# A change to a kernel

A Trainium2 kernel in raw Bass. Each change is traced through the code before it is run; then its result is given, and at the end why.

## The inputs

From the reference program:

~~~python
kernel_name = 'mk_metaformer_d2_conv_nchw1024_r4_d5f992'
~~~

The reference program's inputs, by name, type and shape:

~~~text
x: float32 [4, 256, 24, 24]
L0_conv_global_token: float32 [1, 1, 64]
L0_conv_in_proj_w: float32 [256, 64]
L0_conv_conv_w: float32 [128, 4]
L0_conv_conv_b: float32 [128]
L0_conv_x_proj_w: float32 [36, 128]
L0_conv_dt_proj_w: float32 [128, 4]
L0_conv_dt_proj_b: float32 [128]
L0_conv_A_log: float32 [128, 16]
L0_conv_D: float32 [128]
L0_conv_out_proj_w: float32 [64, 128]
L0_ffn_gate_w: float32 [8, 256]
L0_ffn_w1: float32 [8, 1024, 256]
L0_ffn_w2: float32 [8, 256, 1024]
L1_conv_global_token: float32 [1, 1, 64]
L1_conv_in_proj_w: float32 [256, 64]
L1_conv_conv_w: float32 [128, 4]
L1_conv_conv_b: float32 [128]
L1_conv_x_proj_w: float32 [36, 128]
L1_conv_dt_proj_w: float32 [128, 4]
L1_conv_dt_proj_b: float32 [128]
L1_conv_A_log: float32 [128, 16]
L1_conv_D: float32 [128]
L1_conv_out_proj_w: float32 [64, 128]
L1_ffn_gate_w: float32 [8, 256]
L1_ffn_w13_weight: float32 [8, 1024, 256]
L1_ffn_w2_weight: float32 [8, 256, 512]
~~~

## The kernel

This version passes the check below. Parts that the changes do not touch are left out, as marked.

~~~python
from contextlib import ExitStack, contextmanager
import concourse.bass as bass
from concourse import mybir
F32 = mybir.dt.float32
BF16 = mybir.dt.bfloat16
U32 = mybir.dt.uint32
ALU = mybir.AluOpType
ACT = mybir.ActivationFunctionType
AX = mybir.AxisListType.X
P = 128
BATCH, SIDE = 4, 24
PIX = SIDE * SIDE
TOK = BATCH * PIX
ROWS = 4
PT = ROWS * SIDE
T = 4 * PT
NT = TOK // PT
TPB = PIX // PT
N = 16
TAPS = 4
E = 8
Q = 4
# ... lines 23 to 27 left out
EXP_LN, SILU = "natural_log_exp_and_others", "silu_and_others"
PACK = {}
_at = 0
for _name, _w in (("in_u", 5 * P), ("taps", 5 * P), ("in_z", 2 * P), ("bc", Q * QR), ("brep", Q * P), ("out", 2 * P), ("conv_b", 1), ("dt_b", 1), ("D", 1),
# ... lines 32 to 44 left out
def wait(eng, sem, count):
    if isinstance(count, int) and count <= 0:
        return
    eng.wait_ge(sem, count)
def tile_pairs(eng, body):
    body(0)
    with eng.Fori(1, NT // 2 - 1) as p:
        body(p)
    body(NT // 2 - 1)
# ... lines 54 to 59 left out
        self.sem = {k: new(f"{L}_{k}") for k in ("mean", "cent", "sq", "var", "ln", "rstd", "norm")}
# ... lines 61 to 78 left out
        nc, sem, W, ones = self.nc, self.sem, self.W, self.m["ones_c"]
# ... lines 80 to 101 left out
        nc, sem, W = self.nc, self.sem, self.W
        if q < self.NB:
            self.ready(dve, q)
            dve.wait_ge(sem["mean"], q + 1)
            nc.vector.tensor_tensor(self.block_of(q), self.m["X"][:, :, q * W:(q + 1) * W].rearrange(
                "p i (h w) -> p i h w", w=self.IN), self.both(self.mean_ps(q)), ALU.subtract).then_inc(sem["cent"], 1)
        if q > 1:
            b = q - 2
            dve.wait_ge(sem["rstd"], b + 1)
            nc.vector.tensor_tensor(self.block_of(b), self.block_of(b), self.both(self.rs[:, b % 3, :]), ALU.mult
                                    ).then_inc(sem["norm"], 1)
    def scalar(self, act, q):
        nc, sem, rs = self.nc, self.sem, self.rs
        if q < self.NB:
            act.wait_ge(sem["cent"], q + 1)
            wait(act, sem["var"], q - 1)
            for i in range(2):
                nc.scalar.activation(self.rows(self.sq[:, q % 2, i, :]), self.block_of(q)[:, i], ACT.Square
                                     ).then_inc(sem["sq"], 1)
        if 0 < q <= self.NB:
            b = q - 1
            act.wait_ge(sem["var"], b + 1)
            wait(act, sem["norm"], b - 2)
            nc.scalar.activation(rs[:, b % 3, :], self.var_ps(b), ACT.Ln, bias=self.eps).then_inc(sem["ln"], 1)
            act.wait_ge(sem["ln"], b + 1)
            nc.scalar.activation(rs[:, b % 3, :], rs[:, b % 3, :], ACT.Exp, scale=-0.5).then_inc(sem["rstd"], 1)
def layer_norm(nc, m, L, eps, tok=None, loads=(), x_in=None, settled=()):
    def ready(eng, q):
        if x_in and q % 2 == 0:
            eng.wait_ge(x_in[q // 2], 16)
    with ExitStack() as ctx:
        norm = Norm(nc, m, L, ctx, ctx.enter_context(semaphores(nc)), eps, 0, ready, tok)
        block = ctx.enter_context(nc.Block())
        @block.sync
        def _(sp):
            for dst, src, s in loads:
                sp.dma_start(dst, src).then_inc(s, 16)
            for s in settled:
                sp.wait_ge(s, 16)
        @block.tensor
        def _(pe):
            for q in range(norm.steps):
                norm.tensor(pe, q)
        @block.vector
        def _(dve):
            norm.vector_heads(dve)
            for q in range(norm.steps):
                norm.vector(dve, q)
        @block.scalar
        def _(act):
            nc.scalar.preload_act_table_set(EXP_LN)
            for q in range(norm.steps):
                norm.scalar(act, q)
def softplus_heads(nc, act, sem, s, ps, bias, k):
    def absolute():
        nc.scalar.activation(s["a"], ps, ACT.Abs, bias=bias).then_inc(sem["abs"], 1)
    def relu():
        nc.scalar.activation(s["r"], ps, ACT.Relu, bias=bias).then_inc(sem["relu"], 1)
    def decayed():
        act.wait_ge(sem["abs"], k + 1)
        nc.scalar.activation(s["e"], s["a"], ACT.Exp, scale=-1.0).then_inc(sem["e"], 1)
    def plus_one():
        act.wait_ge(sem["e"], k + 1)
        nc.scalar.activation(s["f"], s["e"], ACT.Identity, bias=1.0).then_inc(sem["f"], 1)
    def minus_one():
        act.wait_ge(sem["f"], k + 1)
        nc.scalar.activation(s["g"], s["f"], ACT.Identity, bias=-1.0).then_inc(sem["g"], 1)
    def log():
        act.wait_ge(sem["f"], k + 1)
        nc.scalar.activation(s["l"], s["f"], ACT.Ln).then_inc(sem["l"], 1)
    return absolute, relu, decayed, plus_one, minus_one, log
def mamba(nc, m, L, wp):
    X, Xn, ps, ident, same = m["X"], m["Xn"], m["ps"], m["ident"], m["same"]
    def par(name, rows=P):
        a, b = PACK[name]
        return wp[0:rows, a:b]
    w_z = par("in_z").rearrange("p (j d) -> p j d", j=2)
    w_out = par("out").rearrange("p (j c) -> p j c", j=2)
    w_b = par("brep").rearrange("p (k m) -> p k m", k=Q)
    FOLDS = ((0, 1, 0), (1, 1, 1), (2, 0, 0), (3, 0, 1), (4, 0, 2))
    with ExitStack() as ctx:
        new = ctx.enter_context(semaphores(nc))
        def sb(name, shape, dt=F32):
            return ctx.enter_context(nc.sbuf_tensor(f"{L}_{name}", shape, dt))
        sem = {k: new(f"{L}_{k}") for k in
               ("u_in z_in u zs bc dt_in bc_out abs relu e f g l lost dt dt_out w b dbu dbu_p da scan carry hc y yz out "
                "res").split()}
        tsem = {k: new(f"{L}_tok_{k}") for k in ("abs", "relu", "e", "f", "g", "l", "sum", "w")}
        s_tok, s_fold, s_negA = new(f"{L}_tok"), new(f"{L}_fold"), new(f"{L}_negA")
        s_cb_row = [new(f"{L}_cb_stored{r}") for r in range(2)]
        s_dw_row = [new(f"{L}_dw_stored{r}") for r in range(2)]
        s_cb = [new(f"{L}_cb_spread{r}") for r in range(2)]
        s_dw = [new(f"{L}_dw_spread{r}") for r in range(2)]
        fold = sb("fold", [P, 5, P])
        diagD = sb("diagD", [P, P])
        negA = sb("negA", [P, 2, N])
        w_dt = sb("w_dt", [P, P])
        carry = sb("carry", [P, 2, N])
        tok = sb("tok", [P, 16])
        ln_one = sb("ln_one", [P, 2])
        u = sb("u", [P, 2, T])
        zs = sb("zs", [P, 2, T])
        sp = {k: sb("sp_" + k, [P, T]) for k in "arefgl"}
        bc = sb("bc", [P, T])
        dw = sb("dw", [P, 2, T])
        cbq = sb("cbq", [P, 2, QR, T])
        dwq = sb("dwq", [P, 2, Q, 2, T])
        dbu = sb("dbu", [P, 6, T])
        dbp = sb("dbp", [P, Q, T])
        h = sb("h", [P, N, T])
        hc = sb("hc", [P, 2 * Q, T])
        yz = sb("yz", [P, T])
        cb_rows, dw_rows = m["cb_rows"], m["dw_rows"]
        def bank(k, w=T):
            return ps[:, k, 0:w]
        def da(r, c):
            return bank((r * N + c) % DA_RING)
        def b_ps(r, k):
            return bank(3 + (r + k) % 2)
        y_ps, ua_ps, zb_ps = bank(5), bank(6), bank(7)
        def js(v):
            return v.rearrange("p (s j) -> p j s", j=2)
        def column(t, img, back):
            return Xn[:, bass.ds(t * (T // 2) + img * PAD + (PAD - back), T // 2)]
        def spread(v):
            return v.unsqueeze(1).to_broadcast([P, 2, T])
        block = ctx.enter_context(nc.Block())
        @block.tensor
        def _(pe):
            def u_in(t, img, which):
                if 0 in which:
                    wait(pe, sem["w"], t)
                    wait(pe, sem["dt_out"], t)
                for k in which:
                    g, j, back = FOLDS[k]
                    mm = nc.tensor.matmul(ua_ps[:, j * (T // 2):(j + 1) * (T // 2)], fold[:, g, :],
                                          column(t, img, back), start=(k in (0, 2)), stop=(k in (1, 4)))
                if 4 in which:
                    mm.then_inc(sem["u_in"], 1)
            def z_in(t, img):
                for j in range(2):
                    mm = nc.tensor.matmul(zb_ps[:, j * (T // 2):(j + 1) * (T // 2)], w_z[:, j, :],
                                          column(t, img, 0), start=True, stop=True)
                mm.then_inc(sem["z_in"], 1)
            def project_bc(t, r):
                pe.wait_ge(sem["u"], t + 1)
                nc.tensor.matmul(zb_ps[0:Q * QR, :], par("bc"), u[:, r, :], start=True, stop=True).then_inc(sem["bc"], 1)
            def project_dt(t, r):
                pe.wait_ge(sem["u"], t + 1)
                nc.tensor.matmul(ua_ps, w_dt[:], u[:, r, :], start=True, stop=True).then_inc(sem["dt_in"], 1)
            def add_relu(t):
                pe.wait_ge(sem["relu"], t + 1)
                nc.tensor.matmul(ua_ps, ident[:], sp["r"][:], start=True, stop=False)
            def add_log(t):
                pe.wait_ge(sem["l"], t + 1)
                nc.tensor.matmul(ua_ps, ident[:], sp["l"][:], start=False, stop=False)
                pe.wait_ge(sem["lost"], t + 1)
                nc.tensor.matmul(ua_ps, ident[:], sp["a"][:], start=False, stop=True).then_inc(sem["dt"], 1)
            def spread_b(t, r, k):
                wait(pe, sem["dbu"], 6 * t + 2 * k - 2)
                nc.tensor.matmul(b_ps(r, k), w_b[:, k, :], u[:, r, :], start=True, stop=True).then_inc(sem["b"], 1)
            def skip(t, r):
                wait(pe, sem["yz"], t)
                nc.tensor.matmul(y_ps, diagD[:], u[:, r, :], start=True, stop=False)
            def sum_y(t, r, k):
                pe.wait_ge(sem["hc"], 8 * t + 2 * k + 2)
                for g in range(Q):
                    mm = nc.tensor.matmul(y_ps[g * QW:(g + 1) * QW, :], same[:, 0:QW], hc[:, (k % 2) * Q + g, :],
                                          start=False, stop=(k == Q - 1))
                mm.then_inc(sem["y"], 1)
            def project_out(t):
                pe.wait_ge(sem["yz"], t + 1)
                for j in range(2):
                    mm = nc.tensor.matmul(zb_ps[:, 0:T // 2], w_out[:, j, :], js(yz[:])[:, j, :],
                                          start=(j == 0), stop=(j == 1))
                mm.then_inc(sem["out"], 1)
            nc.tensor.matmul(bank(0, P), par("xdt", 4), par("dtw", 4), start=True, stop=True).then_inc(s_tok, 1)
            pe.wait_ge(s_fold, 2)
            nc.tensor.matmul(bank(1, 1), fold[:, 0, :], par("tok"), start=True, stop=True).then_inc(s_tok, 1)
            u_in(0, 0, range(5))
            z_in(0, 0)
            pe.wait_ge(s_tok, 4)
            project_dt(0, 0)
            pe.wait_ge(sem["zs"], 1)
            project_bc(0, 0)
            nc.tensor.matmul(bank(4, 1), w_dt[:], tok[:, 0:1], start=True, stop=True).then_inc(s_tok, 1)
            for k in range(Q):
                nc.tensor.matmul(ps[:, 5, k:k + 1], w_b[:, k, :], tok[:, 0:1], start=True, stop=True)
            add_relu(0)
            add_log(0)
            u_in(1, 0, range(5))
            project_dt(1, 1)
            pe.wait_ge(sem["bc_out"], 1)
            project_bc(1, 1)
            spread_b(0, 0, 0)
            pe.wait_ge(tsem["w"], 1)
            mm = nc.tensor.matmul(ps[:, 5, Q:2 * Q], same[:, 0:P], tok[:, 12:16], start=True, stop=True)
            mm.then_inc(s_tok, 1)
            spread_b(0, 0, 1)
            pe.wait_ge(s_tok, 7)
            def tile(t, r, img1, img2, more):
                first = isinstance(t, int) and t == 0
# ... lines 304 to 336 stand in the diff
                tile(2 * p, 0, p // (TPB // 2), (p + 1) // (TPB // 2), 1 if last else 2)
                tile(2 * p + 1, 1, (p + 1) // (TPB // 2), (p + 1) // (TPB // 2), 0 if last else 2)
            tile_pairs(pe, pair)
            sum_y(NT - 1, 1, Q - 1)
            pe.wait_ge(sem["res"], NT - 1)
            project_out(NT - 1)
        @block.scalar
        def _(act):
            heads = {k: v[:] for k, v in sp.items()}
            def silu_u(t, r):
                act.wait_ge(sem["u_in"], t + 1)
                nc.scalar.activation(js(u[:, r, :]), ua_ps.rearrange("p (j s) -> p j s", j=2), ACT.Silu,
                                     bias=par("conv_b")).then_inc(sem["u"], 1)
            def silu_z(t, r):
                act.wait_ge(sem["z_in"], t + 1)
                wait(act, sem["yz"], t - 1)
                nc.scalar.activation(js(zs[:, r, :]), zb_ps.rearrange("p (j s) -> p j s", j=2), ACT.Silu
                                     ).then_inc(sem["zs"], 1)
            def take_bc(t, before):
                act.wait_ge(sem["bc"], t + 1)
                for s, count in before:
                    wait(act, s, count)
                nc.scalar.copy(bc[0:Q * QR, :], zb_ps[0:Q * QR, :]).then_inc(sem["bc_out"], 1)
            def take_dt(t, before):
                act.wait_ge(sem["dt"], t + 1)
                for s, count in before:
                    wait(act, s, count)
                nc.scalar.activation(dw[:, 0, :], ua_ps, ACT.Identity, bias=ln_one[:, 1:2]).then_inc(sem["dt_out"], 1)
            def steps(t):
                return softplus_heads(nc, act, sem, heads, ua_ps, par("dt_b"), t)
            def dt_head(t):
                act.wait_ge(sem["dt_in"], t + 1)
                wait(act, sem["dt"], t)
                steps(t)[0]()
                steps(t)[1]()
            def decay(t, r, p, c):
                at = r * N + c
                if c == 0:
                    act.wait_ge(s_dw[r], 64 * (p + 1))
                if at < DA_RING:
                    wait(act, sem["scan"], 2 * N * p + (-1, 0, -2)[at])
                else:
                    act.wait_ge(sem["scan"], 2 * N * p + at - DA_RING + 1)
                nc.scalar.activation(da(r, c), dwq[:, r, c % Q, 0, :], ACT.Exp, scale=negA[:, 0, c:c + 1]
                                     ).then_inc(sem["da"], 1)
            nc.scalar.preload_act_table_set(EXP_LN)
            nc.scalar.activation(negA[:, 1, :], par("A"), ACT.Exp).then_inc(s_negA, 1)
            act.wait_ge(s_negA, 1)
            nc.scalar.mul(negA[:, 0, :], negA[:, 1, :], -1.0).then_inc(s_negA, 1)
            nc.scalar.activation(ln_one[:, 0:1], m["ones"][:, 0:1], ACT.Ln).then_inc(s_negA, 1)
            act.wait_ge(s_negA, 3)
            nc.scalar.mul(ln_one[:, 1:2], ln_one[:, 0:1], -1.0).then_inc(s_negA, 1)
            act.wait_ge(s_tok, 2)
            nc.scalar.copy(w_dt[:], bank(0, P)).then_inc(s_tok, 1)
            nc.scalar.preload_act_table_set(SILU)
            nc.scalar.activation(tok[:, 0:1], bank(1, 1), ACT.Silu, bias=par("conv_b")).then_inc(s_tok, 1)
            silu_u(0, 0)
            silu_z(0, 0)
            nc.scalar.preload_act_table_set(EXP_LN)
            dt_head(0)
            for step in steps(0)[2:]:
                step()
            take_bc(0, ())
            act.wait_ge(s_tok, 5)
            of_tok = softplus_heads(nc, act, tsem, {k: tok[:, 2 + q:3 + q] for q, k in enumerate("arefgl")},
                                    bank(4, 1), par("dt_b"), 0)
            act.wait_ge(s_negA, 4)
            take_dt(0, ())
            for step in of_tok:
                step()
            nc.scalar.preload_act_table_set(SILU)
            silu_u(1, 1)
            nc.scalar.preload_act_table_set(EXP_LN)
            dt_head(1)
            for step in steps(1)[2:]:
                step()
            take_bc(1, [(s_cb_row[0], 16)])
            act.wait_ge(s_negA, 4)
# ... lines 415 to 441 stand in the diff
                last = isinstance(p, int) and p == NT // 2 - 1
                tile(2 * p, 0, p, 1 if last else 2)
                tile(2 * p + 1, 1, p, 0 if last else 2)
            tile_pairs(act, pair)
        @block.vector
        def _(dve):
            def times_b(t, r, p, k, i):
                dve.wait_ge(sem["b"], 3 * t + k + 1)
                if k == 0 and i == 0:
                    dve.wait_ge(s_dw[r], 64 * (p + 1))
                q = 2 * k + i
                if q >= 3:
                    dve.wait_ge(sem["scan"], t * N + 2 * q - 4)
                else:
                    wait(dve, sem["scan"], (t - 1) * N + 2 * q + 8)
                at = 2 * (q % 3)
                nc.vector.tensor_tensor(dbu[:, at:at + 2, :], dwq[:, r, 2 * i:2 * i + 2, 1, :], spread(b_ps(r, k)),
                                        ALU.mult).then_inc(sem["dbu"], 1)
            def scan(t, c, slot):
                k, g = c // Q, c % Q
                dve.wait_ge(sem["da"], t * N + c + 1)
                if k < Q - 1:
                    dve.wait_ge(sem["dbu"], 6 * t + c // 2 + 1)
                else:
                    dve.wait_ge(sem["dbu_p"], 2 * t + g // 2 + 1)
                wait(dve, sem["hc"], 8 * (t - 1) + c // 2 + 1)
                first = h[:, c, T - 1:T] if slot is None else carry[:, slot, c:c + 1] if isinstance(slot, int) \
                    else carry[:, bass.ds(slot, 1), c:c + 1].rearrange("p a n -> p (a n)")
                nc.vector.tensor_tensor_scan(h[:, c, :], da(t % 2 if isinstance(t, int) else int(slot is None), c),
                                             dbu[:, c % 6, :] if k < Q - 1 else dbp[:, g, :], first, ALU.mult, ALU.add
                                             ).then_inc(sem["scan"], 1)
            def times_u(t, r, before):
                dve.wait_ge(sem["dt_out"], t + 1)
                for s, count in before:
                    wait(dve, s, count)
                nc.vector.scalar_tensor_tensor(out=dw[:, 1, :], in0=ua_ps, scalar=ln_one[:, 1:2], in1=u[:, r, :],
                                               op0=ALU.add, op1=ALU.mult).then_inc(sem["w"], 1)
            def gate(t, r):
                dve.wait_ge(sem["y"], Q * t + Q)
                dve.wait_ge(sem["zs"], t + 1)
                wait(dve, sem["out"], t)
                nc.vector.tensor_tensor(yz[:], zs[:, r, :], y_ps, ALU.mult).then_inc(sem["yz"], 1)
            def residual(t):
                dve.wait_ge(sem["out"], t + 1)
                x = X[:, :, bass.ds(t * PT, PT)].rearrange("p i (h w) -> p i h w", w=SIDE)
                nc.vector.tensor_tensor(x, x, zb_ps[:, 0:T // 2].rearrange("p (h i w) -> p i h w", i=2, w=SIDE), ALU.add
                                        ).then_inc(sem["res"], 1)
            nc.vector.tensor_tensor(fold[:].rearrange("p g d -> p (g d)"), par("in_u"), par("taps"), ALU.mult
                                    ).then_inc(s_fold, 1)
            nc.vector.tensor_scalar(diagD[:], ident[:], par("D"), None, ALU.mult).then_inc(s_fold, 1)
            times_u(0, 0, ())
            dve.wait_ge(s_tok, 6)
            nc.vector.tensor_tensor(carry[:, 1, :].rearrange("p (k g) -> p k g", k=Q),
                                    m["ones"][:, 0:N].rearrange("p (k g) -> p k g", k=Q),
                                    ps[:, 5, 0:Q].unsqueeze(2).to_broadcast([P, Q, Q]), ALU.mult).then_inc(sem["carry"], 1)
            dve.wait_ge(sem["carry"], 1)
            nc.vector.tensor_tensor(carry[:, 0, :].rearrange("p (k g) -> p k g", k=Q),
                                    carry[:, 1, :].rearrange("p (k g) -> p k g", k=Q),
                                    ps[:, 5, Q:2 * Q].unsqueeze(1).to_broadcast([P, Q, Q]), ALU.mult).then_inc(s_tok, 1)
            times_b(0, 0, 0, 0, 0)
            dve.wait_ge(s_tok, 7)
            def tile(t, r, p, slot, last):
                for j in range(N // 2):
                    k, i = (j + 1) // 2, (j + 1) % 2
                    if k < Q - 1:
                        times_b(t, r, p, k, i)
                    elif j == N // 2 - 1 and not last:
                        times_b(t + 1, 1 - r, p + r, 0, 0)
                    scan(t, 2 * j, slot)
                    scan(t, 2 * j + 1, slot)
                    if j == 1 and not last:
                        times_u(t + 1, 1 - r, [(s_dw_row[r], 16 * (p + 1))])
# ... lines 514 to 520 stand in the diff
                last = isinstance(p, int) and p == NT // 2 - 1
                tile(2 * p + 1, 1, p, None, last)
                if not last:
                    dve.wait_ge(sem["scan"], (2 * p + 2) * N)
                    nc.vector.tensor_copy(carry[:, 1, :], h[:, :, T - 1]).then_inc(sem["carry"], 1)
                    dve.wait_ge(sem["carry"], p + 2)
            tile_pairs(dve, pair)
            gate(NT - 1, 1)
            residual(NT - 1)
        @block.gpsimd
        def _(pool):
            def lost(t):
                pool.wait_ge(sem["g"], t + 1)
                nc.gpsimd.tensor_tensor(sp["a"][:], sp["e"][:], sp["g"][:], ALU.subtract).then_inc(sem["lost"], 1)
            def times_c(t, r, p, j):
                k = j // 2
                if j == 0:
                    pool.wait_ge(s_cb[r], 64 * (p + 1))
                if j % 2 == 0:
                    wait(pool, sem["y"], Q * t + k - 1)
                pool.wait_ge(sem["scan"], t * N + 2 * j + 2)
                nc.gpsimd.tensor_tensor(hc[:, 2 * j % 8:2 * j % 8 + 2, :], h[:, 2 * j:2 * j + 2, :],
                                        spread(cbq[:, r, k, :]), ALU.mult).then_inc(sem["hc"], 1)
            def times_b(t, r, p, i):
                if i == 0:
                    pool.wait_ge(s_cb[r], 64 * (p + 1))
                    pool.wait_ge(s_dw[r], 64 * (p + 1))
                    wait(pool, sem["scan"], t * N)
# ... lines 549 to 554 stand in the diff
            pool.wait_ge(tsem["l"], 1)
            pool.wait_ge(s_negA, 4)
            nc.gpsimd.tensor_tensor(tok[:, 10:11], q["l"], ln_one[:, 1:2], ALU.add).then_inc(tsem["sum"], 1)
            pool.wait_ge(tsem["sum"], 2)
            nc.gpsimd.tensor_tensor(q["e"], q["a"], tok[:, 10:11], ALU.add).then_inc(tsem["sum"], 1)
            pool.wait_ge(tsem["relu"], 1)
            pool.wait_ge(tsem["sum"], 3)
            nc.gpsimd.tensor_tensor(tok[:, 8:9], q["e"], q["r"], ALU.add).then_inc(tsem["sum"], 1)
            pool.wait_ge(tsem["sum"], 4)
            nc.gpsimd.tensor_tensor(tok[:, 9:10], tok[:, 8:9], tok[:, 0:1], ALU.mult).then_inc(tsem["sum"], 1)
            pool.wait_ge(tsem["sum"], 5)
# ... lines 566 to 580 stand in the diff
            def count(v):
                return v if isinstance(v, int) else sp_.to_reg(v)
            def send(t, r, p):
                gone, there = count(64 * p), count(16 * (p + 1))
                bc_out, dt_out, w = count(t + 1), count(t + 1), count(t + 1)
                decayed, driven, mixed, driven_p = count((t - 1) * N), count((t - 1) * 6), count((t - 1) * 8), count((t - 1) * 2)
                sp_.wait_ge(sem["bc_out"], bc_out)
                wait(sp_, s_cb[r], gone)
                sp_.dma_start(cb_rows[r].rearrange("n (k t) -> (n k) t", t=T), bc[0:Q * QR, :]).then_inc(s_cb_row[r], 16)
                sp_.wait_ge(sem["dt_out"], dt_out)
                sp_.wait_ge(sem["w"], w)
                wait(sp_, s_dw[r], gone)
                sp_.dma_start(dw_rows[r], dw[:].rearrange("p x t -> p (x t)")).then_inc(s_dw_row[r], 16)
                sp_.wait_ge(s_dw_row[r], there)
                wait(sp_, sem["da"], decayed)
                wait(sp_, sem["dbu"], driven)
                wait(sp_, sem["dbu_p"], driven_p)
                for n in range(Q):
                    sp_.dma_start(dwq[n * QW:(n + 1) * QW, r].rearrange("p g x t -> p g (x t)"),
                                  dw_rows[r].rearrange("(g d) t -> d g t", g=Q)).then_inc(s_dw[r], 16)
                sp_.wait_ge(s_cb_row[r], there)
                wait(sp_, sem["hc"], mixed)
                for n in range(Q):
                    sp_.dma_start(cbq[n * QW:(n + 1) * QW, r].rearrange("p k t -> p (k t)"),
                                  cb_rows[r, n].unsqueeze(0).to_broadcast([QW, QR * T])).then_inc(s_cb[r], 16)
            def pair(p):
                send(2 * p, 0, p)
                send(2 * p + 1, 1, p)
            tile_pairs(sp_, pair)
TS = 128
KT = (2 * TOK + E * (TS - 1)) // TS
NQ = TOK // P
D = 256
KD = (KT + 1) // 2
class Chain:
    def __init__(self, eng, sem):
        self.eng, self.sem, self.n = eng, sem, 0
    def __call__(self, ins):
        self.n += 1
        ins.then_inc(self.sem, 1)
        self.eng.wait_ge(self.sem, self.n)
def route(nc, m, L, gate, grouped):
    ps, iota = m["ps"], m["iota"]
    Xn = m["Xn"][:, 0:2 * TOK].rearrange("p (q i t) -> p q i t", i=2, t=P)
    rows = m["Xn"][:, 0:2 * TOK].rearrange("p (q d) -> p q d", d=D)
    with ExitStack() as ctx:
        new = ctx.enter_context(semaphores(nc))
        def sb(name, shape, dt=F32):
            return ctx.enter_context(nc.sbuf_tensor(f"{L}_{name}", shape, dt))
        sem = {k: new(f"{L}_{k}") for k in
               "turned rows_a rows_d expo ask_e marks rank chain match map".split()}
        s_sent = new(f"{L}_sent")
        lg, mx, ixf, ma, mb, sc, mp, tmp = (sb(k, [P, NQ, E]) for k in ("lg", "mx", "ixf", "ma", "mb", "sc", "mp", "tmp"))
        ix = sb("ix", [P, NQ, E], U32)
        g8 = sb("g8", [P, NQ, E])
        lg2 = sb("lg2", [P, 2, NQ, E])
        one = sb("one", [P, 4, NQ])
        cnt = sb("cnt", [P, 4, E])
        steps = sb("steps", [P, TOK // TS])
        big = sb("big", [P, 2 * KD * E])
        tef = sb("tef", [P, 2 * KD])
        slot = sb("slot", [P, 2, NQ], U32)
        part = sb("part", [P, 2, 2, NQ], U32)
        partf = sb("partf", [P, 2, 2 * NQ])
        at_p = sb("at_p", [P, 2 * NQ, P], BF16)
        at_k = sb("at_k", [P, 2 * NQ, KT], BF16)
        who = sb("who", [P, 2 * NQ, 2, KT], BF16)
        back = sb("back", [P, 4, KT])
        ones_row = m["ones"][:, 0:NQ]
        block = ctx.enter_context(nc.Block())
        def per_token(v):
            return v.unsqueeze(2).to_broadcast([P, NQ, E])
        def per_expert(v):
            return v.unsqueeze(1).to_broadcast([P, NQ, E])
        flat = "p q e -> p (q e)"
        def made(q):
            return ps[:, 1 + q % 4, 0:2 * (P + E)].rearrange("p (i c) -> p i c", i=2)
        @block.tensor
        def _(pe):
            for q in range(NQ):
# ... lines 661 to 801 left out
def experts(nc, m, L, w1, w2, loaded, F, gated):
# ... lines 803 to 809 left out
    with ExitStack() as ctx:
# ... lines 811 to 816 left out
        sem = {k: new(f"{L}_{k}") for k in
               "turned xt staged hid act up out yev take give".split()}
# ... lines 819 to 827 left out
        def tiles(k):
            return KT % 2 if isinstance(k, int) and k == KD - 1 and KT % 2 else 2
# ... lines 830 to 837 left out
        def times(k, r):
            return k // 2 + 1 if isinstance(k, int) else (k - r) // 2 + 1
# ... lines 840 to 873 left out
        def _(pe):
# ... lines 875 to 882 left out
            def body(k, r):
# ... lines 884 to 900 left out
                if not (isinstance(k, int) and k == KD - 1):
# ... lines 902 to 929 left out
        def _(dve):
# ... lines 931 to 940 left out
            def body(k, r):
                n = tiles(k)
                more = tiles(k + 1) if not (isinstance(k, int) and k == KD - 1) else 0
                for h in range(2):
# ... lines 945 to 952 left out
                    if h < more:
                        stage(k + 1, h)
                if more:
                    move_x(k + 1, 1 - r)
                dve.wait_ge(sem["out"], k + 1)
                if not (isinstance(k, int) and k < 2):
# ... lines 959 to 968 left out
def combine(nc, m, L, out=None, then=None):
    X, ps = m["X"], m["ps"]
    NB, G = 4, 6
    with ExitStack() as ctx:
# ... lines 973 to 977 left out
        sem = {k: new(f"{L}_{k}") for k in "scaled mixed turned added".split()}
# ... lines 979 to 1003 left out
        def _(act):
            if norm:
                nc.scalar.preload_act_table_set(EXP_LN)
# ... lines 1007 to 1110 left out
def pack(np, g):
# ... lines 1112 to 1125 left out
    put("bc", np.concatenate([state[1].transpose(1, 0, 2), state[0, Q - 1][:, None]], 1).reshape(Q * QR, P).T)
# ... lines 1127 to 1170 left out
~~~

## The check

Each version is built for the chip and then run in the instruction-level simulator with its race detector on. The run must end, and the outputs must be finite and agree with the reference within bounds. A version can fail by a data race, a semaphore race, a deadlock, NaN or inf, wrong values, a read of memory that it has not written, or a refusal by the build. The simulator fills memory that was never written with NaN and refuses most reads of bytes that still belong to an earlier tile. The race detector takes semaphore waits and drains, with what follows from them, as order. Queue order serves between TensorE's matmuls and transposes, except in the row-tile case below; on another engine it does not order a compute instruction's write after an earlier compute instruction's read, whatever the distance. It also counts as data races, when nothing orders them, two engines on one PSUM bank and 32-partition quadrant, reads included; two matmuls from different row tiles of one tiling mode into one bank and quadrant; and two Pool instructions in which different Q7 cores both read or both write the same 16 partitions, the cores being counted from each operand's start partition. A wait on an engine's compute instruction covers its earlier compute instructions. Most reads of SBUF or PSUM bytes last written under another tensor's name are refused, padding included.

## Change 1, to the kernel above

~~~diff
--- before.py
+++ after.py
@@ -304,33 +304,33 @@
                 if more:
                     add_relu(t + 1)
                     add_log(t + 1)
+                    pe.wait_ge(sem["bc_out"], t + 2)
+                    wait(pe, sem["res"], t - 1)
+                    z_in(t + 1, img1)
                 if not first:
                     sum_y(t - 1, 1 - r, Q - 1)
+                if more == 2:
+                    u_in(t + 2, img2, range(5))
                 spread_b(t, r, 2)
-                if more == 2:
-                    u_in(t + 2, img2, (0, 1))
-                if not first:
-                    if more:
-                        pe.wait_ge(sem["bc_out"], t + 2)
-                    else:
-                        pe.wait_ge(sem["zs"], t + 1)
-                    project_out(t - 1)
-                skip(t, r)
-                if more == 2:
-                    u_in(t + 2, img2, (2, 3, 4))
-                sum_y(t, r, 0)
-                if more:
-                    spread_b(t + 1, 1 - r, 0)
-                    wait(pe, sem["bc_out"], t + 2)
-                    wait(pe, sem["res"], t)
-                    z_in(t + 1, img1)
-                sum_y(t, r, 1)
-                if more:
-                    spread_b(t + 1, 1 - r, 1)
                 if more == 2:
                     project_dt(t + 2, r)
                     pe.wait_ge(sem["zs"], t + 2)
                     project_bc(t + 2, r)
+                skip(t, r)
+                sum_y(t, r, 0)
+                if more:
+                    spread_b(t + 1, 1 - r, 0)
+                if not first:
+                    if more == 2:
+                        pe.wait_ge(sem["bc_out"], t + 3)
+                    elif more:
+                        pe.wait_ge(sem["zs"], t + 2)
+                    else:
+                        pe.wait_ge(sem["res"], t - 1)
+                    project_out(t - 1)
+                sum_y(t, r, 1)
+                if more:
+                    spread_b(t + 1, 1 - r, 1)
                 sum_y(t, r, 2)
             def pair(p):
                 last = isinstance(p, int) and p == NT // 2 - 1
@@ -415,27 +415,24 @@
             def tile(t, r, p, more):
                 for c in range(N):
                     decay(t, r, p, c)
-                    if c == 1 and more:
+                    if c == 2 and more:
                         take_dt(t + 1, [(s_dw_row[r], 16 * (p + 1))])
+                    if c == 5 and more:
+                        nc.scalar.preload_act_table_set(SILU)
+                        silu_z(t + 1, 1 - r)
+                        if more == 2:
+                            silu_u(t + 2, r)
+                        nc.scalar.preload_act_table_set(EXP_LN)
                     if more != 2:
-                        if c == 9 and more:
-                            nc.scalar.preload_act_table_set(SILU)
-                            silu_z(t + 1, 1 - r)
-                            nc.scalar.preload_act_table_set(EXP_LN)
                         continue
+                    if c == 8:
+                        dt_head(t + 2)
                     if c == 9:
-                        nc.scalar.preload_act_table_set(SILU)
-                        silu_u(t + 2, r)
-                        silu_z(t + 1, 1 - r)
-                        nc.scalar.preload_act_table_set(EXP_LN)
-                    if c == 12:
-                        dt_head(t + 2)
-                    if c == 13:
                         steps(t + 2)[2]()
                         take_bc(t + 2, [(s_cb_row[1 - r], 16 * (p + 1 + r))])
-                    if c == 14:
+                    if c == 10:
                         steps(t + 2)[3]()
-                    if c == 15:
+                    if c == 11:
                         steps(t + 2)[4]()
                         steps(t + 2)[5]()
             def pair(p):
@@ -514,7 +511,7 @@
                     if not (isinstance(t, int) and t == 0):
                         if j == 2:
                             gate(t - 1, 1 - r)
-                        if j == 3:
+                        if j == 5:
                             residual(t - 1)
             def pair(p):
                 tile(2 * p, 0, p, (p % (TPB // 2) + 1) // 2, False)
@@ -549,6 +546,7 @@
                 nc.gpsimd.tensor_tensor(dbp[:, 2 * i:2 * i + 2, :], dwq[:, r, 2 * i:2 * i + 2, 1, :],
                                         spread(cbq[:, r, Q, :]), ALU.mult).then_inc(sem["dbu_p"], 1)
             lost(0)
+            lost(1)
             q = {k: tok[:, 2 + i:3 + i] for i, k in enumerate("arefgl")}
             pool.wait_ge(tsem["g"], 1)
             nc.gpsimd.tensor_tensor(q["a"], q["e"], q["g"], ALU.subtract).then_inc(tsem["sum"], 1)
@@ -566,15 +564,16 @@
             nc.gpsimd.tensor_tensor(tok[:, 12:16], tok[:, 9:10].to_broadcast([P, Q]), same[:, P:P + Q], ALU.mult
                                     ).then_inc(tsem["w"], 1)
             def tile(t, r, p, last):
-                if not last:
-                    lost(t + 1)
                 for j in range(N // 2):
                     times_c(t, r, p, j)
                     if j in (1, 2):
                         times_b(t, r, p, j - 1)
+                    if j == 5 and not last:
+                        lost(t + 2)
             def pair(p):
-                tile(2 * p, 0, p, False)
-                tile(2 * p + 1, 1, p, isinstance(p, int) and p == NT // 2 - 1)
+                last = isinstance(p, int) and p == NT // 2 - 1
+                tile(2 * p, 0, p, last)
+                tile(2 * p + 1, 1, p, last)
             tile_pairs(pool, pair)
         @block.sync
         def _(sp_):
~~~

### Trace

1. The hunks in order.
 - PE tile: `z_in(t+1)` (bank 7) moves up behind `add_log`. The whole of `u_in(t+2)` (bank 6) now precedes `spread_b(t, r, 2)` (bank 3 or 4). `project_dt` and `project_bc` of t+2 precede `skip` (bank 5). `project_out(t-1)` (bank 7) moves down behind `spread_b(t+1, 1-r, 0)` with new waits.
 - ACT tile: `take_dt` goes from c 1 to 2, both SiLUs to c 5 (`zs`, `u`), `dt_head` to 8, the softplus steps and `take_bc` to 9-11.
 - DVE: `residual(t-1)` goes from j 3 to j 5 (X, bank 7, `res`).
 - Pool prologue: `lost(1)` is added (`sp["a"]`, `lost`).
 - Pool tile: `lost(t+1)` at the head becomes `lost(t+2)` after j 5, with `last` covering both tiles of the last pair.

2. Does bank 7 get overwritten too early by `z_in(t+1)`? Its new waits are `bc_out` t+2 and `res` t-1. At t=2 these are 4 and 1: `take_bc(3)` has read the bc product, and `residual(0)` has read `project_out(0)` from tile 1. In tile 1 `project_out(0)` itself waits for `bc_out` 4. `silu_z(2)` was read before `project_bc(3)`, which waits for `zs` 3. The bank passes z, bc, out, z in a closed order. In tile NT-2 `project_out` waits for `zs` NT, so the last z is read first. In tile NT-1 the wait is `res` NT-2, the out before it. Bank 7 holds.

3. Do the Pool counts still add up? `lost(0)` and `lost(1)` stand in the prologue. Tile t supplies `lost(t+2)` for t = 0 to NT-3, so the total is NT. `add_log(t+1)` waits for `lost` t+2: at t=0 that is 2, from the prologue. `lost(1)` waits for `g` 2, produced by ACT's `steps(1)` in its prologue. The path there is `silu_u(1, 1)`, then `u_in(1)`, which needs `w` 1 and `dt_out` 1, and these come from `add_log(0)` and `lost(0)`. Nothing on it waits for Pool's token arithmetic, since ACT's `of_tok` waits only on `tsem` counts of its own and on `s_tok` 5, given by PE. No cycle. `lost` writes `sp["a"]`; the next Abs waits for `dt`, which follows PE's read.

4. Does ACT stall at c 5? `silu_z(t+1)` waits for `yz` t, that is `gate(t-1)`, placed after scans 4 and 5 of tile t. Scan 5 needs `da` tN+6, which `decay` at c=5 supplies before the SiLUs. The gate needs `sum_y(t-1, ., 3)`, now behind `z_in(t+1)` only, and that needs `take_bc(t+1)` from c 9 of tile t-1. `silu_u(t+2)` needs `u_in` t+3; PE's `u_in(t+2)` waits for `w` and `dt_out` t+2, given by `times_u(t+1)` after scan 3 and by `take_dt(t+1)` at c=2. All are reachable, so this part does not hang.

5. Do the later ACT pieces hang? `dt_head(t+2)` at c 8 needs `project_dt(t+2)`, which PE issues after `spread_b(t, r, 2)`; that waits only for `dbu` 6t+2. `decay` at 8 needs scan 6, which needs `b` 3t+3 from the same `spread_b`. `take_bc(t+2)` at c 9 needs `project_bc(t+2)`, waiting for `zs` t+2 from c 5. `project_out(t-1)` waits for `bc_out` t+3, and `residual(t-1)` at j 5 comes after scans 10 and 11, whose decays follow c 9. The order is acyclic.

6. Who reads `u[:, r, :]` for tile t, and when is it rewritten? `u` is `[P, 2, T]`, so tile t+2 uses the slot of tile t. The write is `nc.scalar.activation(js(u[:, r, :]), ua_ps..., ACT.Silu` in `silu_u(t + 2, r)`. Its only own wait is `act.wait_ge(sem["u_in"], t + 1)` with t+2 inserted, so `u_in` t+3.
 The readers are `times_u(t)`, `project_dt(t)`, `project_bc(t)`, `spread_b(t, r, 0..2)` and `skip(t, r)`. At t=0, r=0 PE's issue in tile 0 is: `add_relu(1)`, `add_log(1)`, `z_in(1)`, `u_in(2)` with the increment to `u_in` 3, then `spread_b(0, 0, 2)`, `project_dt(2)`, `project_bc(2)`, `skip(0, 0)`.
 `u_in` 3 therefore covers nothing after the fold matmuls. The removed order had folds 2, 3, 4, with the increment, behind both `spread_b(t, r, 2)` and `skip`.

7. Does another wait close it? Before `silu_u(2, 0)` ACT has waited for `scan` up to 4 (decay at c=5: at 5 - 3 + 1 = 3), `dt` 2 and `z_in` 2. The `yz` wait of `silu_z(1)` is for 0, so none. Scans to c=5 use b products k=0 and k=1 only; `b` 3, of `spread_b(0, 0, 2)`, is first waited for by DVE at j=3, for scan 6. No path leads from that matmul, or from `skip(0, 0)`, to the SiLU.
 The figure of 4 above is corrected: the count waited for is 3. The conclusion is unchanged. In a middle trip, t=4, `yz` 4 is reached by `gate(3)` at j=2, again before scan 6.

8. Which way does it go for `skip`? PE runs `project_dt(t+2)` before `skip(t, r)`, and that has `pe.wait_ge(sem["u"], t + 1)` with t+2 inserted: `u` t+3, the very `silu_u(t+2)`. So `skip(t, r)`, whose matmul is `diagD[:], u[:, r, :]`, is forced to run after the overwrite. That one is ordered, and it reads tile t+2's u in place of tile t's, giving a wrong D term. `spread_b(t, r, 2)` has no such order: its read of `u[:, 0, :]` and ACT's write are unordered. The Trainium skill's overview states that the engines are parallel and that unsynced access to the same memory is a hazard.

9. Remaining places: `residual` at j 5 touches X only beside bank 7, closed in step 2. `take_dt` at c 2 keeps its `s_dw_row` wait. `spread_b(t+1, 1-r, 0)` reads the other slot of `u`, before its next overwrite in tile t+1.

10. Two faults stem from one move. The unordered pair `spread_b(0, 0, 2)` against `silu_u(2, 0)` exists on every schedule in tile 0, and a race detector would meet it during the run. The wrong `skip` operand, also certain, would show only in the comparison at the end. The forecast is a data race.

Verdict before the run: it fails with a data race (chance of passing: 3 in 100).

### Result

The version failed with a data race.

~~~text
RaceCondition: Single-core race (core 0)
WRITE(L0_u) without proper synchronization with prior op READ(L0_u) which is PE instruction #72, but this WRITE is only synchronized with PE instructions through #71.
Prior Instruction I-357 :  PE Matmult wait:S[L0_dbu]>=2 out=[dt.float32@ps_set+1536:[[4096, 128], [1, 384]]] in=[dt.float32@L0_u_set:[[768, 128], [1, 384]], dt.float32@L0_wp_set+1812:[[2600, 128], [1, 128]]] start_tensor_calc=True stop_tensor_calc=True tile_size=(128, 128) tile_position=(0, 0)  update:S[L0_b]++1
Current Instruction I-820 : ACT Activation wait:S[L0_u_in]>=3 out=[dt.float32@L0_u_set:[[768, 128], [1, 2], [2, 192]]] in=[dt.float32@ps_set+3072:[[4096, 128], [1, 384]], dt.float32@L0_wp_set+2324:[[2600, 128], [1, 1]], 1, 0] func=ActivationFunctionType.Silu  update:S[L0_u]++1
~~~

## Trying a fix

Steps 6 and 8 already found this: I-357, PE #72, is `spread_b(0, 0, 2)` reading `L0_u`; I-820 is `silu_u(2, 0)`, covered only through #71 by `u_in` 3. For the `u_in` wait of `silu_u` to cover both late reads, the increment must follow both `spread_b(t, r, 2)` and `skip(t, r)`, which moving both up supplies.

~~~diff
--- before.py
+++ after.py
@@ -310,12 +310,11 @@
                 if not first:
                     sum_y(t - 1, 1 - r, Q - 1)
+                spread_b(t, r, 2)
+                skip(t, r)
                 if more == 2:
                     u_in(t + 2, img2, range(5))
-                spread_b(t, r, 2)
-                if more == 2:
                     project_dt(t + 2, r)
                     pe.wait_ge(sem["zs"], t + 2)
                     project_bc(t + 2, r)
-                skip(t, r)
                 sum_y(t, r, 0)
                 if more:
~~~

`u_in` t+3 now covers the last PE reads of tile t's `u`, and `skip` gets the right operand. The new risk is a hang: `silu_u(t+2)` at c 5 now needs `skip(t, r)`, hence `yz` t from `gate(t-1)`. That gate follows scans 4 and 5, whose decays precede the SiLUs, and `silu_z(t+1)` already waits for it. The bank 7 and `lost` counts are unchanged and close. A second hidden fault remains possible but looks unlikely. Chance of passing: 88 in 100.

The patched version passed the check.

The run confirms the patch under the check; it was not run on a chip. It cures the fault: both late reads of tile t's `u` now precede the folds that signal `u_in`, and `skip(t, r)` no longer sits behind the wait on the overwrite. It gives up the early place of `u_in(t + 2, img2, range(5))`: all five folds now follow the `yz` wait of `skip(t, r)`. No run tested the other hunks alone.

## Why change 1 failed

The deciding rule, stated with the check, is that a wait on an engine's compute instruction covers its earlier compute instructions. In the passing kernel folds 2, 3, 4, with the increment, came after both late readers of the `u` slot, so the `u_in` wait of `silu_u` covered them.

A chip would be harmed (not run). The code forces `skip(t)` behind the `u` wait of `project_dt(t+2)`, so it reads tile t+2's `u`, while the blamed read may or may not lose its race.

The trace in hindsight. The forecast of a data race was right. Steps 6 and 7 decided it: `u_in` 3 covers nothing past the folds, and no other wait reaches `spread_b(0, 0, 2)`.

Step 4's "only" is too strong: `add_relu(t+1)` and `add_log(t+1)` still precede that `sum_y` too. The counts they wait for come from tile t-1, so its no-hang conclusion survives.

Step 5 is false in "`decay` at 8 needs scan 6, which needs `b` 3t+3". At c=8 the wait is 8 - 3 + 1 = 6 scans, indices 0 to 5, and these need only `b` 3t+2. Index 6 is first needed at c=9. Its no-hang conclusion survives.

Step 7's "`scan` up to 4" is false; the count is 3, as the step itself corrects. Its "for scan 6" is also wrong: the `times_b` with k=2, i=0 that waits for `b` 3 at j=3 makes the products of scans 8 and 9, and scan 6 only follows it in DVE's program order. The lack of a path to the SiLU stands.

The failing run stopped before it could show the other fault of step 8, `skip` reading overwritten data.

To carry over. When an instruction that signals a semaphore moves earlier on its engine's queue, list the readers of a reused buffer that it used to follow, and check that some wait, direct or through other engines, still orders the overwrite after each of them. Check also that no reader of the old data now sits behind a wait on that overwrite.
